# A change to a kernel

A Trainium2 kernel in raw Bass. Each change is traced through the code before it is run; then its result is given, and at the end why.

## The inputs

From the reference program:

~~~python
kernel_name = 'mk_pixart_resid_d4_seqx_r8_5d45a4'
~~~

The reference program's inputs, by name, type and shape:

~~~text
x: float32 [4, 512, 128]
cond_1024: float32 [4, 128]
ctx_1024: float32 [4, 77, 128]
mask_BxS_bf0: bool [4, 512]
mask_BxS2_bf0: bool [4, 77]
L0_xcond_q_mu: float32 [1, 1, 128]
L0_xcond_q_logsig: float32 [1, 1, 128]
L0_xcond_lnkv_g: float32 [128]
L0_xcond_lnkv_b: float32 [128]
L0_xcond_lnq_g: float32 [128]
L0_xcond_lnq_b: float32 [128]
L0_xcond_lnm_g: float32 [128]
L0_xcond_lnm_b: float32 [128]
L0_xcond_lnp_g: float32 [128]
L0_xcond_lnp_b: float32 [128]
L0_xcond_wk: float32 [128, 128]
L0_xcond_bk: float32 [128]
L0_xcond_wv: float32 [128, 128]
L0_xcond_bv: float32 [128]
L0_xcond_wq: float32 [128, 128]
L0_xcond_bq: float32 [128]
L0_xcond_wu: float32 [128, 128]
L0_xcond_bu: float32 [128]
L0_xcond_w1: float32 [128, 128]
L0_xcond_b1: float32 [128]
L0_xcond_w2: float32 [128, 128]
L0_xcond_b2: float32 [128]
L0_ffn_uzman_embeddings: float32 [8, 128]
L0_ffn_W1: float32 [8, 128, 512]
L0_ffn_b1: float32 [8, 512]
L0_ffn_W2: float32 [8, 512, 128]
L0_ffn_b2: float32 [8, 128]
L0_ffn_onbellek_durumu: float32 [8]
L1_xcond_ln1_w: float32 [128]
L1_xcond_ln1_b: float32 [128]
L1_xcond_ln2_w: float32 [128]
L1_xcond_ln2_b: float32 [128]
L1_xcond_Wq: float32 [1024, 128]
L1_xcond_Wkv: float32 [2048, 128]
L1_xcond_Wo: float32 [128, 1024]
L1_ffn_W1: float32 [8, 128, 512]
L1_ffn_W2: float32 [8, 512, 128]
L1_ffn_Wg: float32 [128, 8]
L1_ffn_bg: float32 [8]
L2_xcond_attn1_wq: float32 [128, 1024]
L2_xcond_attn1_wk: float32 [128, 1024]
L2_xcond_attn1_wv: float32 [128, 1024]
L2_xcond_attn1_wo: float32 [1024, 128]
L2_xcond_attn1_bo: float32 [128]
L2_xcond_attn2_wq: float32 [128, 1024]
L2_xcond_attn2_wk: float32 [128, 1024]
L2_xcond_attn2_wv: float32 [128, 1024]
L2_xcond_attn2_wo: float32 [1024, 128]
L2_xcond_attn2_bo: float32 [128]
L2_xcond_ff_w1: float32 [128, 1024]
L2_xcond_ff_b1: float32 [1024]
L2_xcond_ff_w2: float32 [512, 128]
L2_xcond_ff_b2: float32 [128]
L2_xcond_norm1_w: float32 [128, 256]
L2_xcond_norm1_b: float32 [256]
L2_xcond_norm2_w: float32 [128, 256]
L2_xcond_norm2_b: float32 [256]
L2_xcond_norm3_w: float32 [128, 256]
L2_xcond_norm3_b: float32 [256]
L2_ffn_gate_w: float32 [16, 128]
L2_ffn_gate_b: float32 [16]
L2_ffn_We1: float32 [16, 128, 64]
L2_ffn_be1: float32 [16, 64]
L2_ffn_We2: float32 [16, 64, 128]
L2_ffn_be2: float32 [16, 128]
L2_ffn_We3: float32 [16, 128, 64]
L2_ffn_be3: float32 [16, 64]
L2_ffn_ws1: float32 [128, 128]
L2_ffn_bs1: float32 [128]
L2_ffn_ws2: float32 [128, 128]
L2_ffn_bs2: float32 [128]
L2_ffn_ws3: float32 [128, 128]
L2_ffn_bs3: float32 [128]
L3_xcond_n1_w: float32 [6, 256, 128]
L3_xcond_n1_b: float32 [6, 256]
L3_xcond_n2_w: float32 [6, 256, 128]
L3_xcond_n2_b: float32 [6, 256]
L3_xcond_n3_w: float32 [6, 256, 128]
L3_xcond_n3_b: float32 [6, 256]
L3_xcond_qkv_w: float32 [6, 384, 128]
L3_xcond_so_w: float32 [6, 128, 128]
L3_xcond_cq_w: float32 [6, 128, 128]
L3_xcond_ck_w: float32 [6, 128, 128]
L3_xcond_cv_w: float32 [6, 128, 128]
L3_xcond_co_w: float32 [6, 128, 128]
L3_xcond_f1_w: float32 [6, 512, 128]
L3_xcond_f1_b: float32 [6, 512]
L3_xcond_f2_w: float32 [6, 128, 512]
L3_xcond_f2_b: float32 [6, 128]
L3_ffn_w_router: float32 [128]
L3_ffn_W1: float32 [128, 512]
L3_ffn_b1: float32 [512]
L3_ffn_W2: float32 [512, 128]
L3_ffn_b2: float32 [128]
~~~

## The kernel

This version passes the check below. Parts that the changes do not touch are left out, as marked.

~~~python
import numpy as np
from contextlib import ExitStack
import concourse.bass as bass
from concourse import mybir
from concourse.alu_op_type import AluOpType as ALU
F32 = mybir.dt.float32
BF = mybir.dt.bfloat16
I32 = mybir.dt.int32
U32 = mybir.dt.uint32
U8 = mybir.dt.uint8
ACT = mybir.ActivationFunctionType
AX = mybir.AxisListType.X
NB, NCTX, NL = 4, 77, 6
# ... lines 14 to 38 left out
    def __call__(self, key=None, free=()):
# ... lines 40 to 50 left out
    def at(self, key):
        return self.value(self.tab.get(key, 0))
# ... lines 53 to 55 left out
    def wait_ge(self, sem, value):
        if value > self.seen.get(sem.name, 0):
            self.e.wait_ge(sem, value)
            self.seen[sem.name] = value
class Use:
    known = False
    def __init__(self, ap, before=(), t=0.0, parts=None):
        self.ap, self.before, self.freed, self.t, self.parts = ap, before, [], t, parts
    def clear(self):
        r = []
        for u in self.before:
            if u.before:
                assert u.freed or not Use.known, "a buffer is taken whose use does not end"
                r += [s.value(n) for s, n in u.freed]
        return r
class Bufs:
    def __init__(self, aps):
        self.free = [Use(a) for a in aps]
    def ready(self, n):
        return sorted(u.t for u in self.free)[n - 1] if len(self.free) >= n else None
    def take(self):
        prev = min(self.free, key=lambda u: u.t)
        self.free.remove(prev)
        return Use(prev.ap, prev.parts or [prev])
    def give(self, u, t=0.0):
        u.t = t
        self.free.append(u)
# ... lines 83 to 86 left out
        u.parts = last
# ... lines 88 to 99 left out
        free = [k for k in range(len(self.aps)) if not self.held[k]]
# ... lines 101 to 104 left out
        u.at = (k,)
# ... lines 106 to 118 left out
        return min((t for t, _ in self.times()), default=None)
# ... lines 120 to 122 left out
        u.at = (k, k + 1)
# ... lines 124 to 137 left out
        u.at = (k,)
# ... lines 139 to 142 left out
class Want:
    def __init__(self, chain, bufs=(), after=0.0, bulk=False):
        self.chain, self.bufs, self.after, self.bulk = chain, bufs, after, bulk
        self.kind = "".join(step[0] for step in chain) + ("b" if bulk else "")
# ... lines 147 to 154 left out
        self.bias = o["bias"]
# ... lines 156 to 164 left out
    def emit(self, *step):
        self.order.append(step)
    def spawn(self, gen, owner=None):
        self.live.append([gen, None, None, owner])
# ... lines 169 to 235 left out
class Count:
    def then_inc(self, *a):
        return self
# ... lines 239 to 243 left out
    def value_load(self, *a, **k):
        return 0
def build(nc, d, out):
    ctx = ExitStack()
    with ctx:
        def sb(name, shape, dt=F32):
            return ctx.enter_context(nc.sbuf_tensor(name, shape, dt))[tuple(slice(None) for _ in shape)]
        T, A, V, G = (Sem(nc, ctx, n) for n in ("pe", "act", "dve", "pool"))
        chan = {}
        def D(name):
            if name not in chan:
                chan[name] = Sem(nc, ctx, name, 16)
            return chan[name]
# ... lines 257 to 263 left out
        RT = sb("RT", [128, 16])
# ... lines 265 to 267 left out
        EQS = sb("EQS", [128, 128])
        EN = sb("EN", [8, 132])
        ONB = sb("ONB", [128, 8])
# ... lines 271 to 273 left out
        wA = sb("wA", [128, WA_COLS])
        wB = sb("wB", [128, WB_COLS])
# ... lines 276 to 283 left out
        def view(area, cols):
            r, o = {}, 0
            for name, width in cols:
# ... lines 287 to 296 stand in the diff
            pass
# ... lines 298 to 301 left out
        slots = [[nc.dram_tensor(f"{n}{i}", (2944, 128), F32, kind="Internal").ap() for n in ("zslots", "yslots")] for i in range(2)]
# ... lines 303 to 323 left out
            c.ar = sb(n + "ar", [128, ARENA])
# ... lines 325 to 359 left out
        for c in cos:
            a, o = c.ar, [9712]
            def small(n, o=o, a=a):
                o[0] += n
# ... lines 364 to 378 stand in the diff
                r.over, r.upto = (wide[:, 64 * k:64 * k + 64].rearrange("p (a b) -> p a b", a=8) for k in range(2))
                r.past = wide[:, 0:8 * nk].rearrange("p (k e) -> p k e", k=nk)
                r.own, r.ids = own_[:, 0:nk], ids[:, 0:nk].bitcast(I32)
                r.blocks, r.ends, r.base = (share[:, 8 * k:8 * k + 8] for k in range(3))
                r.rank = rank.rearrange("p (t e) -> p t e", t=8)
# ... lines 384 to 390 stand in the diff
        for c in cos:
            e, o = Co(), [2300]
            def cut(n, o=o, a=c.ar):
# ... lines 394 to 398 left out
            e.y, e.z, e.zT, e.ring = cut4(512, 4), Bufs([cut4(512, 4)]), Bufs([cut(512)]), Bufs([cut(512)])
            e.st, e.mv, e.ve, e.rs, e.sm = cut4(24, 4), cut4(8, 4), cut(4), cut(4), cut4(768, 12)
# ... lines 401 to 406 stand in the diff
        cx = Co()
        cx.st, cx.mv = (cos[0].ar[:, o:o + 4 * k].rearrange("p (t d) -> p t d", t=4) for o, k in ((10000, 6), (10024, 2)))
        cx.ve, cx.rs = cos[0].ar[:, 10032:10036], cos[0].ar[:, 10036:10040]
# ... lines 410 to 433 left out
        for e in six:
            f, o = Co(), [4960 * (e.i // 2)]
            def own(n, o=o, a=cos[e.i % 2].ar):
# ... lines 437 to 472 left out
        def j4(ap, j, n=128):
            return ap[:, n * j:n * j + n]
        def bc4(ap):
            return ap.unsqueeze(1).to_broadcast([128, 4, ap.shape[1]])
# ... lines 477 to 484 left out
        ids = [0]
# ... lines 486 to 488 left out
        plan = Plan()
        emit, order = plan.emit, plan.order
# ... lines 491 to 519 left out
        first = {}
# ... lines 521 to 532 left out
        def stage0(c, b):
# ... lines 534 to 550 left out
            while "eqs" not in first:
                yield
            t = yield from do("s0d", c, z, chain=[("V", 1.4)], after=max(t, first["eqs"]))
            c.z.give(z, t)
            for it in range(3):
                k = uid()
                zt, key, tz = yield from ln_T(c, c.y, c.zT, t, None, None, "A")
                yield from do("s0base", c, ("base", k), w["bu"], chain=[("G", 1.3)], after=t)
                while b not in first:
# ... lines 560 to 629 left out
        def ahead(gates, rest, c):
# ... lines 631 to 637 left out
            plan.spawn(second(), c)
            yield from rest(c, c.i, *g)
# ... lines 640 to 650 stand in the diff
                    plan.spawn(init64(c), c)
# ... lines 652 to 654 left out
        def opening(c):
            yield from stage0(c, c.i)
            through(c.i)
            if c.i < 2:
                while "en" not in first:
# ... lines 660 to 666 stand in the diff
        def chain(c):
            for name, run in (("1", lambda: routed(c, "1")), ("2", lambda: both(stage2, c)),
# ... lines 669 to 678 left out
                if name not in begun:
                    begun[name] = c
# ... lines 681 to 694 stand in the diff
                        plan.spawn(init6())
                    elif name == "5":
                        emit("lay0", 1, "5")
        def attn64(c, w, q, qkey, segs, yb, tz, AO):
# ... lines 699 to 703 left out
            nk, nc_ = o, len(chunks)
# ... lines 705 to 865 left out
        def routed(c, name):
            r, n = c.route[name], uid()
            nk, nb = r.nk, (r.nk + 3) // 4
            got, slots, loaded, have = [], [], {}, {}
# ... lines 870 to 899 left out
            def shares(k, q, b, m, t):
                t = yield from do("s1h", q, m, r, n, k, chain=[("V", 1.4)], after=t)
                (u, h), t = yield Want([("T", .6), ("A", .6)], [banks, c.ring], t)
# ... lines 903 to 909 stand in the diff
            plan.spawn(gates(1, c.alt, 2 + c.i), c)
# ... lines 911 to 914 left out
            emit("rank", r, n, u)
            banks.give(u, t[1])
# ... lines 917 to 925 stand in the diff
                    for m in range(r.top):
# ... lines 927 to 944 left out
            def store(h, m, y, t):
# ... lines 946 to 948 left out
            for i in range(nk + 1):
                if i < nk:
# ... lines 951 to 953 left out
                    wb, zt = loaded[i][0], have[i // 4][0]
# ... lines 955 to 961 left out
                if i >= 1:
                    k = i - 1
                    h, wb, th = hs.pop(k)
                    end = k % 4 == 3 or k == nk - 1
# ... lines 966 to 989 left out
        def stage4(c, b):
# ... lines 991 to 999 left out
            zt, key, tz = yield from ln_T(c, y, c.zT, t, s, sh)
# ... lines 1001 to 1007 stand in the diff
                begun["4b"] = c
                emit("gate", ("w_w4b", "w4b"))
# ... lines 1010 to 1072 left out
        def ln6(c, t, scale, bias, by="G"):
# ... lines 1074 to 1313 left out
        plan.merge([stage6(c) for c in six] + [context6()], six)
        fence("6")
        def sync(e):
            w = Waits(e)
# ... lines 1318 to 1324 stand in the diff
                e.dma_start(X, d["x"]).then_inc(*D("ld_x")("x"))
                e.dma_start(CST, d["cst"]).then_inc(*D("ld_c")("c"))
                e.dma_start(wB[:, 0:d["w0"].shape[1]], d["w0"]).then_inc(*D("w_w0")("w0"))
                e.dma_start(MU8, d["mk"]).then_inc(*D("ld_m")("m"))
                e.dma_start(MROW, d["mrow"]).then_inc(*D("ld_r")("r"))
                e.dma_start(CTXT, d["ctxT"]).then_inc(*D("ld_t")("t"))
# ... lines 1331 to 1352 stand in the diff
                    w.wait_ge(*s)
                e.dma_start(x.ap[:, 0:m, :], r.ZD[512 * h:512 * h + 128 * m, :].rearrange("(k p) d -> p k d", p=128)
                            ).then_inc(*D(f"zl{r.i}_{h % 2}")(("zl", n, h)))
            def ysd(r, n, h, m, y):
                w.wait_ge(*V.at(("ye", n, h)))
                e.dma_start(r.YD[512 * h:512 * h + 128 * m, :].rearrange("(k p) d -> p k d", p=128),
                            y.ap[:, 0:128 * m].rearrange("p (k d) -> p k d", k=m)).then_inc(*D(f"ys{r.i}")(("ys", n), free=[y]))
            def lay0(l, f):
                for s in (T, A, V, G):
                    w.wait_ge(*s.at(("f", f)))
                e.dma_start(lay_at[l], d["lay"][l]).then_inc(*D(f"w_l{l}")(("lay", l)))
            def lay(l, ms):
                for m in ms:
                    w.wait_ge(*T.at(("fx2", m)))
                    w.wait_ge(*G.at(("yb", m)))
                e.dma_start(lay_at[l % 2], d["lay"][l]).then_inc(*D(f"w_l{l}")(("lay", l)))
            def lay7(ms):
                for m in ms:
                    w.wait_ge(*T.at(("fx2", m)))
                    w.wait_ge(*G.at(("yb", m)))
                e.dma_start(wB[:, 0:d["w7"].shape[1]], d["w7"]).then_inc(*D("w_w7")("w7"))
            def i6m():
                w.wait_ge(*D("st_m").at("m"))
                w.wait_ge(*V.at(("i64", 0)))
                for q in (T, A, V, G):
                    w.wait_ge(*q.at(("f", "4")))
                def fill(dst, rows, n):
                    e.dma_start(dst, ON2[rows, 0:n].unsqueeze(1).to_broadcast([rows.stop - rows.start, 32, n])
                                ).then_inc(*D("mk6")("mk"))
# ... lines 1382 to 1384 left out
                for b in range(4):
                    Q = six[b].QS.rearrange("p s (t q) -> p (s t) q", t=4)
                    K = six[b].KS.rearrange("p s (t q) -> p (s t) q", t=4)
                    for p in (0, 64):
                        fill(Q[p + 54:p + 55], slice(0, 1), 128)
                        e.dma_start(six[b].KS[p + 54:p + 55, :, :], MSCR[b:b + 1, 0:512].unsqueeze(1).to_broadcast([1, 8, 512])
                                    ).then_inc(*D("mk6")("mk"))
# ... lines 1392 to 1402 left out
            def rd(ch, n, a, ncol, S, runs, sfree, R):
# ... lines 1404 to 1409 left out
            def md(c, n0, h):
# ... lines 1411 to 1414 left out
            def mw(c, n0):
# ... lines 1416 to 1419 left out
            def rq(c, n0, g):
                w.wait_ge(*A.at(("rs", n0, g)))
                e.dma_start(c.Q16, c.R[0][0:97:32, :]).then_inc(*D(f"rq{c.i}")(("rq", n0, g)))
            def rw(c, n0, g):
                w.wait_ge(*V.at(("rv", n0, g)))
                e.dma_start(c.RD, c.Q16).then_inc(*D(f"rw{c.i}")(("rw", n0, g)))
            def rb(c, n0, g):
                w.wait_ge(*D(f"rw{c.i}").at(("rw", n0, g)))
                for p in range(2):
                    for h in range(2):
                        e.dma_start(c.R[p][64 - 64 * h:128 - 64 * h, :], c.RD[2 * p + h:2 * p + h + 1, :].to_broadcast([64, 512])
                                    ).then_inc(*D(f"rb{c.i}_{p}")(("rb", n0, g + p)))
            def store(b):
# ... lines 1433 to 1442 stand in the diff
# ... lines 1443 to 1446 left out
            def pre():
# ... lines 1448 to 1522 left out
            def gate_mm(c, n, zt, key, u, rhs, nr):
                w.wait_ge(*A.at(key))
                for s in u.clear():
                    w.wait_ge(*s)
                for j in range(4):
                    i = e.matmul(u.ap[:, nr * j:nr * j + nr], j4(zt.ap, j), rhs, start=True, stop=True)
                i.then_inc(*T(("gt", n)))
            def s1g(c, m, zt, key, u, r, n, k):
                w.wait_ge(*V.at("rt"))
# ... lines 1532 to 1538 stand in the diff
                    w.wait_ge(*V.at(("C", n, k)))
# ... lines 1540 to 1542 left out
                for k in range(1, 8):
                    e.matmul(u.ap[:, 8 * k:64], W1["ones"].bitcast(BF), r.CB[:, 0:64 - 8 * k], start=False, stop=k == 7, skip_group_check=True)
                for k in range(8):
# ... lines 1546 to 1551 stand in the diff
                for j in range(m):
# ... lines 1553 to 1574 stand in the diff
                C = smv(c, 5, 4, 8)
# ... lines 1576 to 1579 left out
                    i = e.transpose(j4(u.ap, j)[0:nr, :], C[:, j, :], IDN)
# ... lines 1581 to 1586 stand in the diff
                    i = e.matmul(j4(u.ap, j), j4(h.ap, j)[0:nr, :], rows, start=True, stop=True)
                i.then_inc(*T(("br2", n), free=[h]))
            def ex1(n, zt, z, key, w1, f, b1, u, h):
# ... lines 1590 to 1592 left out
                e.matmul(u.ap, w1, z, start=True, stop=True).then_inc(*T(("ex1", n), free=[zt] if zt else []))
# ... lines 1594 to 1902 left out
            def s7r(c, n, key, zt, u, prev):
# ... lines 1904 to 1906 left out
                e.matmul(u.ap, W7["wr"], zt.ap, start=True, stop=True).then_inc(*T(("s7r", n)))
            run(dict(gate=gate, fence=fence, pre=pre, cx2=cx2, ada=ada_, lnt=lnt, s0a=s0a, s0b=s0b, s0c=s0c, s0s=s0s, s0u=s0u,
                     s0w1=s0w1, s0w2=s0w2, en=en, s1g=s1g, s3g=s3g, s5g=s5g, br1=br1, br2=br2, ex1=ex1, ex2=ex2,
                     rank=rank, zbt=zbt, re1=re1, re2=re2, s2z=s2z, endz=endz, pq=pq, pk=pk, pv=pv, mx=mx, mxc=mxc, mt=mt, sc=sc, av=av, dv=dv, wo=wo, ff1=ff1,
                     ff2=ff2, s5t=s5t, s5e=s5e, s5f=s5f, s5o=s5o, lnt6=lnt6, rp=rp, v8=v8, vc=vc, m8=m8, m8c=m8c,
                     m8t=m8t, m8w=m8w, s8=s8, a8=a8, o8=o8, t8=t8, wo8=wo8, fx1=fx1, fx2=fx2, s7r=s7r, bar=bar))
        def scalar(e):
# ... lines 1914 to 1920 stand in the diff
# ... lines 1921 to 1926 left out
            def pre2():
                w.wait_ge(*D("w_w0").at("w0"))
                e.activation(EQS, W0["qls"], ACT.Exp).then_inc(*A("eqs"))
# ... lines 1930 to 1968 left out
            def re1(r, n, k, zt, wb, u, h, end):
                w.wait_ge(*T.at(("re1", n, k)))
                for s in h.clear():
                    w.wait_ge(*s)
                if r.name == "3":
# ... lines 1974 to 1980 stand in the diff
# ... lines 1981 to 1984 left out
                else:
                    e.activation(h.ap, u.ap, f, bias=b1).then_inc(*A(("h", n), free=[u]))
# ... lines 1987 to 2021 left out
            def ff1(c, m, i, zt, z, key, u, u2, hp, h):
# ... lines 2023 to 2025 left out
            def s5g(c, n, zt, key, u):
                lg = smv(c, 1, 4, 16)
# ... lines 2028 to 2034 left out
            def s5e(c, n, i, zt, key, ct, us, h):
                b1 = W5["be1"][:, i:i + 1] if i < 8 else W5["bs1"]
# ... lines 2037 to 2096 left out
        def vector(e):
            w = Waits(e)
            xs, rcs, mss = {}, {}, {}
            def gate(k):
# ... lines 2101 to 2106 left out
            def pre():
# ... lines 2108 to 2146 left out
            def s0b(c, n, u):
                w.wait_ge(*T.at(("s0b", n)))
                e.tensor_copy(c.ar[:, 240:240 + NCTX], u.ap[:, 0:NCTX]).then_inc(*V())
# ... lines 2150 to 2157 left out
                                ).then_inc(*V(("s0vw", n), free=[u]))
            def s0d(c, z):
                w.wait_ge(*A.at(("z", z.n)))
                w.wait_ge(*A.at("eqs"))
                e.tensor_tensor(c.y, z.ap, bc4(EQS), ALU.mult).then_inc(*V(free=[z]))
                w.wait_ge(*V.now())
                e.tensor_tensor(c.y, c.y, bc4(W0["qmu"]), ALU.add).then_inc(*V())
            def s0p(c, z):
                w.wait_ge(*A.at(("z", z.n)))
                e.tensor_tensor(c.y, z.ap, bc4(W0["lpg"]), ALU.mult).then_inc(*V(free=[z]))
                w.wait_ge(*V.now())
                e.tensor_tensor(c.y, c.y, bc4(W0["lpb"]), ALU.add).then_inc(*V())
# ... lines 2170 to 2197 left out
            def s0w2(c, k, h, u):
                w.wait_ge(*T.at(("s0w2", k)))
                w.wait_ge(*G.at(("base2", k)))
                e.tensor_tensor(c.y, v4(u.ap), v4(c.ar[:, 1700:2212]), ALU.add).then_inc(*V(free=[u]))
# ... lines 2202 to 2212 left out
            def ada1():
# ... lines 2214 to 2220 stand in the diff
                w.wait_ge(*G.at("enp"))
                e.tensor_scalar(EN[:, 130:131], EN[:, 129:130], 1e-8, None, ALU.add).then_inc(*V())
                w.wait_ge(*V.now())
# ... lines 2224 to 2231 stand in the diff
                g, n = v.shape[1], v.shape[2]
# ... lines 2233 to 2269 left out
            def s1h(c, m, r, n, k):
# ... lines 2271 to 2273 left out
                w1, w2 = (r.wt[q][:, 4 * k:4 * k + 4] for q in range(2))
# ... lines 2275 to 2284 left out
            def br2(c, b, n, u, h, rows, nr):
# ... lines 2286 to 2297 left out
                    e.tensor_tensor(B2, v4(acc.ap), bc4(W7["b2"]), ALU.add).then_inc(*V(free=[acc]))
# ... lines 2299 to 2356 left out
            def rv(c, n0, g):
                w.wait_ge(*D(f"rq{c.i}").at(("rq", n0, g)))
                e.reciprocal(c.Q16, c.Q16).then_inc(*V(("rv", n0, g)))
            def dm(c, n0, g, ao):
                w.wait_ge(*D(f"rb{c.i}_{g % 2}").at(("rb", n0, g)))
                w.wait_ge(*A.at(("ev", n0, g)))
                e.tensor_tensor(ao, ao, c.R[g % 2], ALU.mult).then_inc(*V(("dm", n0, g)))
            def wo(c, n0, g, wo_, u, yb, ao):
                w.wait_ge(*T.at(("wo", n0, g // 2)))
                w.wait_ge(*V.now())
                e.tensor_tensor(yb, yb, v4(u.ap), ALU.add).then_inc(*V(free=[u]))
# ... lines 2368 to 2378 stand in the diff
                w.wait_ge(*T.at(("rank", n)))
                e.tensor_tensor(r.over, bcE(u.ap[:, 64:72], 8), each(W1["over"], 8), ALU.is_gt).then_inc(*V())
                w.wait_ge(*V.now())
                e.tensor_reduce(r.blocks, r.over, AX, ALU.add).then_inc(*V())
                tt(r.upto, W1["upto"].rearrange("p (a b) -> p a b", a=8), each(r.blocks, 8), ALU.mult)
                w.wait_ge(*V.now())
                e.tensor_reduce(r.ends, r.upto, AX, ALU.add).then_inc(*V())
                tt(r.base, r.ends, r.blocks, ALU.subtract)
                w.wait_ge(*V.now())
                e.tensor_tensor(r.past, bcE(W1["block"][:, 0:r.nk], 8), each(r.ends, r.nk), ALU.is_ge).then_inc(*V())
                e.tensor_scalar(r.base, r.base, 128.0, None, ALU.mult).then_inc(*V())
                w.wait_ge(*V.now())
                e.tensor_reduce(r.own, r.past, AX, ALU.add).then_inc(*V())
                e.tensor_tensor(r.rank, u.ap[:, 0:64].rearrange("p (t n) -> p t n", t=8), each(r.base, 8), ALU.add).then_inc(*V(free=[u]))
                w.wait_ge(*V.now())
                e.tensor_scalar(r.ids, r.own, 7.0, None, ALU.min).then_inc(*V(("ids", n)))
                own = (r.over, r.upto)
# ... lines 2396 to 2403 left out
            def re2(r, n, k, h, wb, acc, y):
# ... lines 2405 to 2411 left out
            def ya(r, n, k):
# ... lines 2413 to 2424 left out
            def yb_(c, vec):
                w.wait_ge(*V.now())
                e.tensor_tensor(c.y, c.y, bc4(vec), ALU.add).then_inc(*V())
            def ff1(c, m, i, zt, z, key, u, u2, hp, h):
# ... lines 2429 to 2432 left out
                e.scalar_tensor_tensor(out=h, in0=u2.ap, scalar=W4F["b1"][:, i:i + 1], in1=c.T[:, i % 3, :],
                                       op0=ALU.add, op1=ALU.mult).then_inc(*V(("ffh", m, i), free=[u2]))
            def ff2(c, m, hs, hp, w2, u):
# ... lines 2436 to 2438 left out
            def sel():
                for q in (T, A, G):
                    w.wait_ge(*q.at(("f", "3")))
                e.tensor_copy(SEL.rearrange("p (e n) -> p e n", e=16), bcE(IDN[:, 0:16], 64)).then_inc(*V("sel"))
# ... lines 2443 to 2494 left out
                    e.tensor_tensor(h.ap, h.ap, us[2].ap, ALU.mult).then_inc(*V(("s5h", n, i), free=[us[2]]))
# ... lines 2496 to 2581 left out
            def s7c(c, j):
                SR, J1, EQ = c.T[:, 0, :], c.T[:, 1, :], c.T[:, 2, :]
# ... lines 2584 to 2607 left out
                lnz(cx, "ctx", CT, CZ, None, NCTX)
# ... lines 2609 to 2615 stand in the diff
            w = Waits(e)
            def fence(f):
                G.mark(("f", f))
            def zs(r, n, j, m):
                w.wait_ge(*D("st_z").at("z"))
                w.wait_ge(*V.at(("pos", n)))
                e.indirect_dma_start(out=r.ZD, out_offset=bass.IndirectOffsetOnAxis(ap=r.pos[m][:, j:j + 1], axis=0), in_=r.Z[:, j, :],
                                     in_offset=None).then_inc(*D(f"zs{r.i}")(("zs", n)))
            def yg(r, n, j, m):
                w.wait_ge(*D(f"ys{r.i}").at(("ys", n)))
                e.indirect_dma_start(out=r.G[m][:, j, :], out_offset=None, in_=r.YD,
                                     in_offset=bass.IndirectOffsetOnAxis(ap=r.pos[m][:, j:j + 1], axis=0)
                                     ).then_inc(*D(f"yg{r.i}_{j // 4}")(("yg", n, j // 4)))
            def bar(f):
                for s in (T, A, V, G):
                    w.wait_ge(*s.at(("f", f)))
            def pre():
# ... lines 2633 to 2674 left out
                e.tensor_tensor(S.ap, P0.ap if P0 else S.ap, P.ap, ALU.add).then_inc(*G(("S", n0, g), free=[P0, P] if P0 else [P]))
# ... lines 2676 to 2700 left out
                e.tensor_tensor(c.y, c.y, bc4(vec), ALU.add).then_inc(*G(("yb", m)))
            run(dict(zs=zs, yg=yg, fence=fence, pre=pre, ln=ln, cx0=cx0, pre2=pre2, lnb=lnb, s0base=s0base, en=en, s1g=s1g, sa=sa, bar=bar,
                     lng=lng, rp=rp, rps=rps, ybg=ybg))
        def run(steps):
            for name, *args in order:
                if name in steps:
                    steps[name](*args)
# ... lines 2708 to 2713 left out
        block = ctx.enter_context(nc.Block())
# ... lines 2715 to 2718 left out
        block.gpsimd(gpsimd)
CST_COLS = [("ident", 128), ("rope", 1024), ("condT", 4), ("first", 16), ("last", 8)]
# ... lines 2721 to 2728 stand in the diff
W5_COLS = [("gw", 16), ("gb", 16), ("We1", 1024), ("We3", 1024), ("We2", 1024), ("be1", 8), ("be3", 8),
           ("be2", 128), ("ws1", 128), ("ws3", 128), ("ws2", 128), ("bs1", 1), ("bs3", 1), ("bs2", 128)]
LAY_COLS = [(n, 256) for n in ("q", "k", "cq", "ck")] + [(n, 128) for n in ("v", "so", "cv", "co")] + \
# ... lines 2732 to 2738 stand in the diff
    return np.ascontiguousarray(np.broadcast_to(np.asarray(v).reshape(1, -1), (n, np.asarray(v).size)))
def _col(v):
    return np.asarray(v).reshape(-1, 128).T
def _pad(a):
    r = np.zeros((128, a.shape[1]), a.dtype)
    r[:a.shape[0]] = a
    return r
# ... lines 2746 to 2750 left out
def _pack(cols, parts):
    out = []
    for name, n in cols:
        a = np.asarray(parts[name])
        a = a.reshape(a.shape[0], -1)
        assert a.shape == (128, n), (name, a.shape, n)
        out.append(a)
    return np.ascontiguousarray(np.concatenate(out, axis=1))
def arrays_of(I):
# ... lines 2760 to 2777 left out
                                "first": _tile(np.arange(16, 0, -1, dtype=f)),
# ... lines 2779 to 2789 left out
    r["w0"] = _pack(W0_COLS, {
# ... lines 2791 to 2795 left out
        "lmb": _col(g("lnm_b")), "b1": _col(g("b1"))})
# ... lines 2797 to 2805 stand in the diff
                              "l2w": _col(g("ln2_w")), "l2b": _col(g("ln2_b"))})
    g = lambda n: I["L1_ffn_" + n]
# ... lines 2808 to 2817 stand in the diff
    r["w4a"] = _pack(W4A_COLS, at(1))
    r["w4b"] = _pack(W4A_COLS, at(2))
    r["w4f"] = _pack(W4F_COLS, {"w1": g("ff_w1"), "w2": _rows(g("ff_w2")), "b1": _col(g("ff_b1")), "b2": _tile(g("ff_b2"))})
# ... lines 2821 to 2845 left out
        "W2": _rows(g("W2")), "b2": _tile(g("b2")), "iota": _tile(np.arange(512, dtype=f)),
# ... lines 2847 to 2862 left out
~~~

## The check

Each version is built for the chip and then run in the instruction-level simulator with its race detector on. The run must end, and the outputs must be finite and agree with the reference within bounds. A version can fail by a data race, a semaphore race, a deadlock, NaN or inf, wrong values, a read of memory that it has not written, or a refusal by the build. The simulator fills memory that was never written with NaN and refuses most reads of bytes that still belong to an earlier tile. The race detector takes semaphore waits and drains, with what follows from them, as order. Queue order serves between TensorE's matmuls and transposes, except in the row-tile case below; on another engine it does not order a compute instruction's write after an earlier compute instruction's read, whatever the distance. It also counts as data races, when nothing orders them, two engines on one PSUM bank and 32-partition quadrant, reads included; two matmuls from different row tiles of one tiling mode into one bank and quadrant; and two Pool instructions in which different Q7 cores both read or both write the same 16 partitions, the cores being counted from each operand's start partition. A wait on an engine's compute instruction covers its earlier compute instructions. Most reads of SBUF or PSUM bytes last written under another tensor's name are refused, padding included.

## Change 1, to the kernel above

~~~diff
--- before.py
+++ after.py
@@ -287,10 +287,12 @@
                 r[name] = area[:, o:o + width]
                 o += width
             return r
-        W0, W1, W2 = view(wB, W0_COLS), view(wA[:, 7980:], W1_COLS), view(wB, W2_COLS)
-        W4A, W4B, W5, W7 = view(wA, W4A_COLS), view(wB, W4A_COLS), view(wA, W5_COLS), view(wB, W7_COLS)
+        W0, W1, W2 = view(wB, W0_COLS), view(wA[:, 8224:], W1_COLS), view(wB, W2_COLS)
+        W4A, W4B, W5, W7 = view(wB, W4A_COLS), view(wA, W4A_COLS), view(wB, W5_COLS), view(wA, W7_COLS)
+        W3 = view(wA[:, 8192:], W3_COLS)
+        WX = {"1": wA[:, 0:8224].rearrange("p (e n) -> p e n", e=8), "3": wA[:, 0:8192].rearrange("p (e n) -> p e n", e=8)}
         W4F = view(wA[:, 4224:], W4F_COLS)
-        lay_at = [wB[:, 0:LCOLS], wA[:, 0:LCOLS]]
+        lay_at = [wA[:, 0:LCOLS], wB[:, 0:LCOLS]]
         WL = [view(a, LAY_COLS) for a in lay_at]
         SEL = wA[:, 7200:8224]
         class Co:
@@ -364,15 +366,15 @@
                 return a[:, o[0] - n:o[0]]
             one, own_, slot, place, share = (small(n) for n in (128, 24, 16, 16, 32))
             ids, cb, wide, rank = small(24), small(32), small(184), small(64)
-            for name, top, nk, fourth in (("1", 2, 23, wA[:, 5896 + 1028 * c.i:6924 + 1028 * c.i]), ("3", 1, 15, a[:, 7432:8460])):
+            for name, top, nk in (("1", 2, 23), ("3", 1, 15)):
                 r = Co()
                 c.route[name] = r
                 r.i, r.name, r.top, r.nk = c.i, name, top, nk
                 r.Z = a[:, 0:1024].rearrange("p (t d) -> p t d", t=8)
                 r.G = [r.Z, a[:, 1024:2048].rearrange("p (t d) -> p t d", t=8)]
                 r.B = Bufs([a[:, o:o + 512].rearrange("p (k d) -> p k d", k=4) for o in (1024, 1536)])
-                r.wring = [a[:, o:o + 1028] for o in (2560, 5376, 6404)] + [fourth]
-                r.W, r.zT = Bufs(r.wring), Bufs([c.T[:, 0, :], c.T[:, 1, :]])
+                r.all, r.W = WX[name], Bufs([a[:, o:o + 516] for o in (2560, 5376, 6404, 7432)])
+                r.zT = Bufs([c.T[:, 0, :], c.T[:, 1, :]])
                 r.Y = Bufs([areas[c.i][:, 0:512], areas[c.i][:, 512:1024]])
                 r.O = [one[:, 64 * k:64 * k + 64].rearrange("p (t e) -> p t e", t=8) for k in range(2)]
                 r.CB = cb.bitcast(BF)
@@ -384,7 +386,7 @@
                 r.slot = [slot[:, 8 * k:8 * k + 8] for k in range(2)]
                 r.pos = [place[:, 8 * k:8 * k + 8].bitcast(U32) for k in range(2)]
                 r.wt = [c.sm[:, 8 + k, 0:8] for k in range(2)]
-                r.pack, r.wide = {"1": "x1", "3": "x3"}[name], {"1": 1028, "3": 1024}[name]
+                r.w2 = {"1": 516, "3": 512}[name]
                 r.f, r.table = {"1": (ACT.Gelu, "gelu"), "3": (ACT.Gelu_apprx_tanh, "tanh")}[name]
                 r.ZD, r.YD = c.ZD, c.YD
         four = list(cos)
@@ -401,6 +403,8 @@
             e.ar = cut(2300)
             four.append(e)
         c0 = cos[0]
+        W1E = view(c0.ar[:, 9200:], W1E_COLS)
+        B2 = EQS[0:8, :]
         MROW = c0.T[0:4, 2, 0:160].bitcast(U8)[:, 0:NKM]
         MROWB = c0.T[0:4, 2, 160:480].bitcast(BF)[:, 0:NKM]
         MSCR = nc.dram_tensor("mscr", (4, NKM), BF, kind="Internal").ap()
@@ -640,11 +644,12 @@
             while not got:
                 yield
             yield from rest(q, 2 + c.i, *got[0])
-        begun, done, quarter, zero, issued = {}, {}, [], set(), {"w1", "w2", "w4a", "w4f"}
+        begun, done, quarter, zero, issued = {}, {}, [], set(), {"x1", "w2"}
         def through(what):
             zero.add(what)
             if len(zero) == 5:
                 fence("0")
+                emit("load", "w1b", "EQ", "0")
                 emit("load", "w2", "wB", "0")
                 plan.stage("1")
                 for c in cos:
@@ -660,7 +665,7 @@
                     yield
                 c.work = ORDER["0"]["stagger"] + ORDER["1"]["apart"] * c.i
                 yield from chain(c)
-        PACK = {"1": "w1", "2": "w2", "3": "w1", "4": "w4a", "5": "w5"}
+        PACK = {"1": "x1", "2": "w2", "3": "x3", "4": "w4a", "5": "w5"}
         def loads(pack, area, f):
             yield from do("load", pack, area, f, chain=[("S", .4)], after=max(plan.clock[k] for k in "TAVG"))
             issued.add(pack)
@@ -681,14 +686,21 @@
                     if name != "1":
                         plan.stage(name)
                     emit("gate", ("w_" + PACK[name], PACK[name]))
+                    if name == "3":
+                        emit("gate", ("w_w3", "w3"))
                 c.work += ORDER[name].get("shift", 0.0) * c.i
                 yield from run()
                 done.setdefault(name, []).append(c)
                 if len(done[name]) == 2:
                     fence(name)
-                    if name == "2":
-                        plan.spawn(loads("w4b", "wB", "2"))
+                    if name == "1":
+                        emit("load", "w3", "w3", "1")
+                        plan.spawn(loads("x3", "x3", "1"))
+                    elif name == "2":
+                        plan.spawn(loads("w4a", "wB", "2"))
                     elif name == "3":
+                        plan.spawn(loads("w4b", "wA", "3"))
+                        plan.spawn(loads("w4f", "wF", "3"))
                         emit("sel")
                     elif name == "4":
                         emit("lay0", 0, "4")
@@ -903,7 +915,7 @@
                 emit("br1", q, m, u, h, 8)
                 banks.give(u, t[1])
                 (u,), t = yield Want([("T", .95), ("V", .69)], [banks], t[1])
-                emit("br2", q, b, m, u, h, W1["b2"][0:8, :], 8)
+                emit("br2", q, b, m, u, h, B2, 8)
                 banks.give(u, t[1])
                 c.ring.give(h, t[0])
                 ends.append(t[1])
@@ -917,9 +929,9 @@
             tp = t[1]
             def weights():
                 for k in range(nk):
-                    (wb,), t = yield Want([("S", .8)], [r.W], tp)
-                    emit("wl", r, n, k, wb)
-                    loaded[k] = wb, t[0] + 2.0
+                    (wb,), t = yield Want([("V", .65)], [r.W], tp)
+                    emit("wc", r, n, k, wb)
+                    loaded[k] = wb, t[0]
             def scatter():
                 t = tp
                 for j in range(8):
@@ -1001,7 +1013,7 @@
             quarter.append(c)
             if len(quarter) == 4:
                 emit("fence", "4a")
-                plan.spawn(loads("w5", "wA", "4a"))
+                plan.spawn(loads("w5", "wB", "4a"))
             while "w4b" not in issued or "w4f" not in issued:
                 yield
             if "4b" not in begun:
@@ -1318,7 +1330,10 @@
             def load(pack, area, f):
                 for s in (T, A, V, G):
                     w.wait_ge(*s.at(("f", f)))
-                o = {"wA": wA, "wB": wB, "wC": wA[:, 7168:], "wF": wA[:, 4224:]}[area]
+                if pack == "x3":
+                    e.dma_start(WX["3"], d["x3"].rearrange("e p n -> p e n")).then_inc(*D("w_x3")("x3"))
+                    return
+                o = {"wA": wA, "wB": wB, "wF": wA[:, 4224:], "EQ": B2, "w3": wA[:, 8192:]}[area]
                 e.dma_start(o[:, 0:d[pack].shape[1]], d[pack]).then_inc(*D("w_" + pack)(pack))
             def pre():
                 e.dma_start(CT, d["ctx"]).then_inc(*D("ld_ctx")("ctx"))
@@ -1331,22 +1346,14 @@
                 for lo, hi, a in AW:
                     e.dma_start(a, d["ada"][:, 128 * lo:128 * hi]).then_inc(*D("w_ada")("ada"))
                 e.dma_start(AB, d["ada"][:, 42 * 128:42 * 129]).then_inc(*D("w_ada")("ada"))
-                e.dma_start(wA[:, 7980:7980 + d["w1"].shape[1]], d["w1"]).then_inc(*D("w_w1")("w1"))
-                e.dma_start(wA[:, 0:4224], d["w4a"]).then_inc(*D("w_w4a")("w4a"))
-                e.dma_start(wA[:, 4224:5896], d["w4f"]).then_inc(*D("w_w4f")("w4f"))
+                e.dma_start(wA[:, 8224:8224 + d["w1"].shape[1]], d["w1"]).then_inc(*D("w_w1")("w1"))
+                e.dma_start(c0.ar[:, 9200:9200 + d["w1e"].shape[1]], d["w1e"]).then_inc(*D("w_w1")("w1"))
+                e.dma_start(WX["1"], d["x1"].rearrange("e p n -> p e n")).then_inc(*D("w_x1")("x1"))
                 w.wait_ge(*V.at("mrowb"))
                 e.dma_start(MSCR, MROWB).then_inc(*D("st_m")("m"))
                 for c in cos:
                     e.dma_start(c.ZD.rearrange("(k p) d -> k p d", p=128), d["none"].unsqueeze(0).to_broadcast([23, 128, 128])
                                 ).then_inc(*D("st_z")("z"))
-            def wl(r, n, k, wb):
-                w.wait_ge(*V.at(("ids", n)))
-                for s in wb.clear():
-                    w.wait_ge(*s)
-                x = e.value_load(r.ids[0:1, k:k + 1], min_val=0, max_val=7)
-                j = next(j for j, a in enumerate(r.wring) if a is wb.ap)
-                e.dma_start(wb.ap[:, 0:r.wide], d[r.pack][bass.ds(x, 1), :, :].rearrange("o p n -> (o p) n")
-                            ).then_inc(*D(f"wl{r.i}_{j}")(("wl", n, k)))
             def zl(r, n, h, m, x):
                 w.wait_ge(*D(f"zs{r.i}").at(("zs", n)))
                 for s in x.clear():
@@ -1433,10 +1440,11 @@
                 w.wait_ge(*V.at(("x7", b)))
                 o = out.rearrange("b (t p) e -> p b t e", p=128)
                 e.dma_start(o[:, b], xb(b)).then_inc(*D("st_o")("o"))
-            run(dict(load=load, pre=pre, wl=wl, zl=zl, ysd=ysd, lay0=lay0, lay=lay, lay7=lay7, i6m=i6m, rd=rd, md=md, mw=mw, rq=rq, rw=rw, rb=rb, out=store))
+            run(dict(load=load, pre=pre, zl=zl, ysd=ysd, lay0=lay0, lay=lay, lay7=lay7, i6m=i6m, rd=rd, md=md, mw=mw, rq=rq, rw=rw, rb=rb, out=store))
             w.wait_ge(*D("st_o").at("o"))
         def tensor(e):
             w = Waits(e)
+            own = {}
             def gate(k):
                 w.wait_ge(*D(k[0]).at(k[1]))
             def fence(f):
@@ -1532,7 +1540,7 @@
                 gate_mm(c, m, zt, key, u, RT, 16)
                 zt.freed.append((T, T.n))
             def s3g(c, m, zt, key, u, r, n, k):
-                gate_mm(c, m, zt, key, u, W1["wg"], 8)
+                gate_mm(c, m, zt, key, u, W3["wg"], 8)
                 zt.freed.append((T, T.n))
             def rank(r, n, u):
                 for k in range(2):
@@ -1546,6 +1554,9 @@
                     i = e.matmul(u.ap[:, 64:72], W1["ones"].bitcast(BF), r.CB[:, 8 * k:8 * k + 8], start=k == 0, stop=k == 7)
                 i.then_inc(*T(("rank", n)))
             def zbt(r, n, h, m, x, u, zt):
+                w.wait_ge(*V.at(("ids", n)))
+                for j in range(m):
+                    own[n, 4 * h + j] = e.value_load(r.ids[0:1, 4 * h + j:4 * h + j + 1], min_val=0, max_val=7)
                 w.wait_ge(*D(f"zl{r.i}_{h % 2}").at(("zl", n, h)))
                 for s in u.clear():
                     w.wait_ge(*s)
@@ -1553,22 +1564,22 @@
                     i = e.transpose(j4(u.ap, j), x.ap[:, j, :], IDN)
                 i.then_inc(*T(("zbt", n, h), free=[x]))
             def re1(r, n, k, zt, wb, u, h, end):
-                j = next(j for j, a in enumerate(r.wring) if a is wb.ap)
                 w.wait_ge(*A.at(("zb", n, k // 4)))
-                w.wait_ge(*D(f"wl{r.i}_{j}").at(("wl", n, k)))
+                w.wait_ge(*V.at(("wc", n, k)))
                 for s in u.clear():
                     w.wait_ge(*s)
                 for j in range(4):
                     i = e.matmul(j4(u.ap, j), j4(wb.ap, j), j4(zt.ap, k % 4), start=True, stop=True)
-                i.then_inc(*T(("re1", n, k), free=[zt] if end else []))
+                i.then_inc(*T(("re1", n, k), free=[zt, wb] if end else [wb]))
             def re2(r, n, k, h, wb, acc, y):
                 w.wait_ge(*A.at(("re1", n, k)))
                 if k % 4 == 0:
                     for s in acc.clear():
                         w.wait_ge(*s)
                 for j in range(4):
-                    i = e.matmul(j4(acc.ap, k % 4), j4(h.ap, j), j4(wb.ap, 4 + j), start=j == 0, stop=j == 3)
-                i.then_inc(*T(("re2", n, k), free=[h, wb]))
+                    w2 = r.all[:, bass.ds(own[n, k], 1), r.w2 + 128 * j:r.w2 + 128 * j + 128].rearrange("p e n -> p (e n)")
+                    i = e.matmul(j4(acc.ap, k % 4), j4(h.ap, j), w2, start=j == 0, stop=j == 3)
+                i.then_inc(*T(("re2", n, k), free=[h]))
             def s5g(c, n, zt, key, u):
                 gate_mm(c, n, zt, key, u, W5["gw"], 16)
             def br1(c, n, u, h, nr):
@@ -1581,6 +1592,7 @@
                 i.then_inc(*T(("br1", n)))
             def br2(c, b, n, u, h, rows, nr):
                 w.wait_ge(*A.at(("br1", n)))
+                w.wait_ge(*D("w_w1b").at("w1b"))
                 for s in u.clear():
                     w.wait_ge(*s)
                 for j in range(4):
@@ -1914,7 +1926,7 @@
             w = Waits(e)
             def gate(k):
                 w.wait_ge(*D(k[0]).at(k[1]))
-                if k[0] != "w_w1":
+                if k[0] != "w_x1":
                     w.wait_ge(*V.at("ada"))
             def fence(f):
                 A.mark(("f", f))
@@ -1974,7 +1986,7 @@
                     e.activation(h.ap, u.ap, r.f).then_inc(*A(("re1", n, k), free=[u]))
                     return
                 for j in range(4):
-                    i = e.activation(j4(h.ap, j), j4(u.ap, j), r.f, bias=wb.ap[:, 1024 + j:1025 + j])
+                    i = e.activation(j4(h.ap, j), j4(u.ap, j), r.f, bias=wb.ap[:, 512 + j:513 + j])
                 i.then_inc(*A(("re1", n, k), free=[u, wb]))
             def ex1(n, zt, z, key, w1, f, b1, u, h):
                 w.wait_ge(*T.at(("ex1", n)))
@@ -2214,7 +2226,7 @@
                 w.wait_ge(*V.now())
                 e.tensor_scalar(ADA[:, 0:21, :], ADA[:, 0:21, :], 1.0, None, ALU.add).then_inc(*V("ada"))
             def en(u):
-                E = W1["E"][0:8, :]
+                E = W1E["E"][0:8, :]
                 w.wait_ge(*D("w_w1").at("w1"))
                 e.scalar_tensor_tensor(out=EN[:, 0:128], in0=E, scalar=1.0, in1=E, op0=ALU.mult, op1=ALU.mult,
                                        accum_out=EN[:, 128:129]).then_inc(*V("en0"))
@@ -2224,8 +2236,8 @@
                 e.reciprocal(EN[:, 131:132], EN[:, 130:131]).then_inc(*V())
                 w.wait_ge(*V.now())
                 e.tensor_scalar(EN[:, 0:128], E, EN[:, 131:132], None, ALU.mult).then_inc(*V("en"))
-                e.tensor_scalar(ONB, W1["onb"], 0.1, None, ALU.mult).then_inc(*V())
-                e.tensor_copy(RT[:, 0:8], W1["ET"]).then_inc(*V())
+                e.tensor_scalar(ONB, W1E["onb"], 0.1, None, ALU.mult).then_inc(*V())
+                e.tensor_copy(RT[:, 0:8], W1E["ET"]).then_inc(*V())
                 w.wait_ge(*T.at("en"))
                 e.tensor_copy(RT[:, 8:16], u.ap[:, 0:8]).then_inc(*V("rt", free=[u]))
             def first_max(v, oh, mx_, m2, prio):
@@ -2368,11 +2380,17 @@
             def s3g(c, m, zt, key, u, r, n, k):
                 lg, C = smv(c, 2, 4, 8), r.O[0][:, 4 * k:4 * k + 4, :]
                 w.wait_ge(*T.at(("gt", m)))
-                e.tensor_tensor(lg, u.ap[:, 0:32].rearrange("p (t n) -> p t n", t=4), bc4(W1["bg"]), ALU.add
+                e.tensor_tensor(lg, u.ap[:, 0:32].rearrange("p (t n) -> p t n", t=4), bc4(W3["bg"]), ALU.add
                                 ).then_inc(*V(free=[u]))
                 first_max(lg, C, c.sm[:, 0, 24:28], c.sm[:, 0, 28:32], cc["first"][:, 8:16])
                 w.wait_ge(*V.now())
                 e.tensor_copy(r.CB[:, 32 * k:32 * k + 32].rearrange("p (t n) -> p t n", t=4), C).then_inc(*V(("C", n, k)))
+            def wc(r, n, k, wb):
+                w.wait_ge(*V.at(("ids", n)))
+                for s in wb.clear():
+                    w.wait_ge(*s)
+                x = e.value_load(r.ids[0:1, k:k + 1], min_val=0, max_val=7)
+                e.tensor_copy(wb.ap[:, 0:r.w2], r.all[:, bass.ds(x, 1), 0:r.w2].rearrange("p e n -> p (e n)")).then_inc(*V(("wc", n, k)))
             def rank(r, n, u):
                 def each(v, k):
                     return v.unsqueeze(1).to_broadcast([128, k, v.shape[1]])
@@ -2609,7 +2627,7 @@
             run(dict(gate=gate, fence=fence, bar=bar, pre=pre, pre3=pre3, pre4=pre4, cx0=cx0, cx1=cx1, ln=ln, lnz=lnz, s0a=s0a,
                      s0b=s0b, s0c=s0c, s0d=s0d, s0p=s0p, s0s=s0s, s0u=s0u, s0w2=s0w2, xadd=xadd, ada=ada_, ada1=ada1,
                      en=en, s1g=s1g, s1h=s1h, br2=br2, ex2=ex2, i64=i64, s2z=s2z, mx=mx, mxc=mxc, ms=ms, rv=rv, dm=dm,
-                     wo=wo, s3g=s3g, rank=rank, re2=re2, ya=ya, yb=yb_, ff1=ff1, ff2=ff2, sel=sel, s5g=s5g, s5h=s5h, s5e=s5e, s5o=s5o, mk6=mk6,
+                     wo=wo, s3g=s3g, wc=wc, rank=rank, re2=re2, ya=ya, yb=yb_, ff1=ff1, ff2=ff2, sel=sel, s5g=s5g, s5h=s5h, s5e=s5e, s5o=s5o, mk6=mk6,
                      rp=rp, m8=m8, m8c=m8c, m8t=m8t, m8w=m8w, o8=o8, wo8=wo8, fx2=fx2,
                      s7r=s7r, s7c=s7c, s7w=s7w))
         def gpsimd(e):
@@ -2721,8 +2739,9 @@
 ADA_COLS = [("w", 42 * 128), ("b", 42)]
 W0_COLS = [(n, 128) for n in ("wk", "wv", "wqT", "wu", "w1", "w2", "bu", "b2", "lpg", "lpb", "qmu", "qls")] + \
     [("cond", 512)] + [(n, 1) for n in ("kvg", "kvb", "bk", "bv", "lqg", "lqb", "bq", "lmg", "lmb", "b1")]
-W1_COLS = [("ET", 8), ("E", 128), ("b2", 128), ("onb", 8), ("wg", 8), ("bg", 8), ("over", 8), ("upto", 64), ("block", 23),
-           ("before", 64), ("ones", 64)]
+W1_COLS = [("over", 8), ("upto", 64), ("block", 23), ("before", 64), ("ones", 64)]
+W1E_COLS = [("ET", 8), ("E", 128), ("onb", 8)]
+W3_COLS = [("wg", 8), ("bg", 8)]
 W2_COLS = [("wq", 1024), ("wk", 1024), ("wv", 1024), ("wo", 1024), ("l1w", 1), ("l1b", 1), ("l2w", 1), ("l2b", 1)]
 W4A_COLS = [("wq", 1024), ("wk", 1024), ("wv", 1024), ("wo", 1024), ("bo", 128)]
 W4F_COLS = [("w1", 1024), ("w2", 512), ("b1", 8), ("b2", 128)]
@@ -2732,7 +2751,7 @@
     [("f1", 512), ("f2", 512), ("f1b", 4), ("f2b", 128)]
 W7_COLS = [("wr", 128), ("W1", 512), ("b1", 4), ("W2", 512), ("b2", 128), ("iota", 512), ("idx", 4)]
 LCOLS = sum(n for _, n in LAY_COLS)
-WA_COLS = 7980 + sum(n for _, n in W1_COLS)
+WA_COLS = 8224 + sum(n for _, n in W1_COLS)
 WB_COLS = max(sum(n for _, n in c) for c in (W0_COLS, W2_COLS, W4A_COLS, W5_COLS))
 ARENA = 10900
 def _tile(v, n=128):
@@ -2797,9 +2816,10 @@
     exp1 = lambda w: w.transpose(1, 0, 2).reshape(128, -1)
     g = lambda n: I["L0_ffn_" + n]
     E = g("uzman_embeddings")
-    parts = {"ET": E.T, "E": _pad(E), "b2": _pad(g("b2")), "onb": _tile(g("onbellek_durumu"))}
+    r["w1e"] = _pack(W1E_COLS, {"ET": E.T, "E": _pad(E), "onb": _tile(g("onbellek_durumu"))})
+    r["w1b"] = np.ascontiguousarray(g("b2"))
     inner = lambda w: w.reshape(8, 4, 128, 128).transpose(0, 2, 1, 3).reshape(8, 128, 512)
-    r["x1"] = np.ascontiguousarray(np.concatenate([g("W1"), inner(g("W2")), g("b1").reshape(8, 4, 128).transpose(0, 2, 1)], axis=2))
+    r["x1"] = np.ascontiguousarray(np.concatenate([g("W1"), g("b1").reshape(8, 4, 128).transpose(0, 2, 1), inner(g("W2"))], axis=2))
     g = lambda n: I["L1_xcond_" + n]
     r["w2"] = _pack(W2_COLS, {"wq": g("Wq").T, "wk": g("Wkv")[:1024].T, "wv": g("Wkv")[1024:].T,
                               "wo": _crossed(g("Wo").T), "l1w": _col(g("ln1_w")), "l1b": _col(g("ln1_b")),
@@ -2808,10 +2828,10 @@
     r["x3"] = np.ascontiguousarray(np.concatenate([g("W1"), inner(g("W2"))], axis=2))
     r["none"] = np.zeros((128, 128), f)
     halves = lambda a: np.ascontiguousarray((a.astype(f).view(np.uint32) >> 16).astype(np.uint16)).view(f)
-    parts.update({"wg": g("Wg"), "bg": _tile(g("bg")), "over": _tile(128.0 * np.arange(8, dtype=f)),
+    r["w3"] = _pack(W3_COLS, {"wg": g("Wg"), "bg": _tile(g("bg"))})
+    r["w1"] = _pack(W1_COLS, {"over": _tile(128.0 * np.arange(8, dtype=f)),
                   "upto": _tile(np.tril(np.ones((8, 8), f))), "block": _tile(np.arange(23, dtype=f)),
                   "before": halves(np.triu(np.ones((128, 128), f), 1)), "ones": halves(np.ones((128, 128), f))})
-    r["w1"] = _pack(W1_COLS, parts)
     g = lambda n: I["L2_xcond_" + n]
     at = lambda k: {"wq": g(f"attn{k}_wq"), "wk": g(f"attn{k}_wk"), "wv": g(f"attn{k}_wv"),
                     "wo": _crossed(g(f"attn{k}_wo")), "bo": _tile(g(f"attn{k}_bo"))}
~~~

### Trace

1. The hunks in order.
 - Views: W1 moves to wA 8224; W4A, W4B, W5 and W7 swap between wA and wB; W3 and WX are new; `lay_at` swaps.
 - Route: the `wring` of 1028-column slots becomes four 516-column slots; `r.all` and `r.w2` are new.
 - W1E goes into c0.ar at 9200; B2 is EQS[0:8].
 - Plan: `w1b`, `w3`, `x3`, `w4a`, `w4b`, `w4f` and `w5` loads; `PACK`; the w3 gate; `weights` emits `wc`.
 - Sync: the `load` areas and the `pre` loads change, and `wl` is removed.
 - Tensor: `own`, `zbt` value loads, `re1` waits on `wc`, `re2` reads `r.all` at a register offset, `br2` waits for w1b.
 - Scalar: gate name and bias column 512.
 - Vector: W1E and W3 operands, and the new `wc`.
 - Host: column lists, WA_COLS and the packs.

2. Space. The old W1 is 8+128+128+8+8+8+8+64+23+64+64 = 511, so WA_COLS was 8491. The new W1 is 8+64+23+64+64 = 223, giving 8447. wA shrinks by 44 columns. The longest WX is 8·1028 = 8224, which ends where W1 starts. WX["3"] ends at 8192, and W3 takes 8192:8208, below W1. No overlap while both are live.

3. Packs. x1 is now W1 (512), b1 (4), W2 (512). `wc` copies 0:516, the bias is read at 512+j, and `re2` reads from `r.w2 + 128 * j`, which is 516..1027 for j up to 3. x3 has W1 (512) and W2 (512) with `r.w2` 512. The offsets agree.

4. Is a `wb` slot overwritten while it is in use? `wc` waits on `wb.clear()`. In "1" the frees come from `re1` on TensorE (`free=[zt, wb]` or `[wb]`) and on ScalarE (`free=[u, wb]`). In "3" only TensorE reads the slot. Trip k=0 fills slot 0; trip 4 may reuse it after those counts; trip 22 is alike. `re1` waits `V.at(("wc", n, k))`. Closed.

5. Register offsets. `zbt` on TensorE waits `V.at(("ids", n))` before it loads h's ids. For nk=23, h=5 holds three, so own[n,20..22] exist before `re2` with k=20..22. `wc` waits on the same key. `r.all` on TensorE is behind the stage gate on `w_x1` or `x3`. The second operand has dim 0 as the partitions and one row of 128 columns, which is legal.

6. Do the W1 reads still have a wait, now that the gate names `x1`? Vector's `en` waits `D("w_w1").at("w1")`. `w_w1` is incremented by two DMAs under one key, so the last increment gives the full count. TensorE's `s1g` waits `V.at("rt")`, which follows. Closed. W1E at 9200:9344 lies below the small area that starts at 9712; some of the other cuts are left out, so that range is not fully shown.

7. B2 over EQS. The w1b load waits on all four engines' fence "0", after the `s0d` reads. `br2` waits on `w_w1b`. Closed.

8. SEL over 7200:8224 overwrites the tail of x3 and all of w3. `sel` waits on T, A and G fence "3"; Vector's reads in `wc` lead through `re1` on TensorE to that fence. Closed. The w4b and w4f loads into wA also wait on every engine's fence "3". The w4a load into wB waits on fence "2", after W2's use.

9. The swapped areas, load by load. `w4a` goes to "wB", matching W4A. `w4b` goes to "wA", matching W4B; `w4f` goes to "wF". `w5` goes to "wB", matching W5, after fence "4a". `lay0` and `lay` use `lay_at`, so layers 0, 2 and 4 now land in wA and 1, 3 and 5 in wB. `lay0(0, "4")` comes after W4B and W4F, and `lay0(1, "5")` after W5. These agree.

10. Who loads W7? The diff makes it `view(wA, W7_COLS)`. Its loader is `lay7`, which lies between two Sync hunks and is untouched: `e.dma_start(wB[:, 0:d["w7"].shape[1]], d["w7"])`. The width is 128+512+4+512+128+512+4 = 1800 columns. So w7 is written to wB 0:1800, and TensorE's `s7r` reads `W7["wr"]` from wA 0:128, where layer 4's columns were last put. Those bytes are written, under the name wA, so that read is not of unwritten memory; it yields finite, wrong weights.

11. What does the stray write meet in wB? NL is 6, so layer 5 is in `lay_at[1]`, now wB. `lay7(ms)` waits only on `fx2` and `yb` of `ms`, the same form as `lay(l, ms)`, whose target is the area of layer l−2. Before the change wB held layer 4, and the load could go as soon as layer 4's readers were done, with layer 5 safe in wA. The call that supplies `ms` is left out. If `ms` are layer 4's keys, as the old area requires at the least and the shared form suggests, then nothing orders the write after layer 5's reads of wB 0:1800 (q, k, cq, ck and more). Nor does `lay7` wait for layer 5's own DMA into wB; the Trainium skill's DMA page says that two DMAs on one queue are not ordered in their writes. That is a DMA write against unordered TensorE reads.

12. If `ms` were layer 5's keys, the write would be ordered and only the wrong W7 values would remain.

13. Weighing. The slots, offsets, gates and fences of the expert path hold. The W7 view and its loader part ways on every schedule. With the early prefetch that the code's form suggests, the forecast is a data race on wB between the w7 load and layer 5's reads, met before the values can be compared; wrong values are the second possibility.

Verdict before the run: it fails with a data race (chance of passing: 4 in 100).

### Result

The version deadlocked.

~~~text
DeadlockException: Deadlock detected!
simulate(): machine quiescent with 52 timeline(s) still parked — deadlock:
  core 0 I-2091: parked on SemWait { wait: SyncWait { sync_type: semaphore, id: 116, ant_name: Some("s_w_w1b0"), wait_mode: sem_ge_imm, wait_value: Some(16), wait_reg: None }, receive_overhead_ns: 29 }
  core 0 I-24087: parked on SemWait { wait: SyncWait { sync_type: semaphore, id: 113, ant_name: Some("s_pe0"), wait_mode: sem_ge_imm, wait_value: Some(110), wait_reg: None }, receive_overhead_ns: 8 }
[cut]
~~~

## Trying a fix

I-2091 waits for 16 on `s_w_w1b0`, the wait the change put into `br2`. Its load waits for fence "0" on all engines, emitted only when `zero` holds five entries. But `opening` lets the first two chains enter stage 1 once "en" exists, so TensorE can meet `br2` before its own fence "0": a cycle that step 7 missed. I-24087's 110 on `s_pe0` likely follows. Dropping the fence would overwrite EQS while later `s0d` steps read it. b2 therefore needs rows dead by stage 1: `EN[:, 0:128]` has eight partitions and is finished at `T.at("en")`, so the load goes at the end of `pre`. Step 10's slip is mended too: `lay7` must fill wA, where W7 now lies and layer 4 is the old occupant.

~~~diff
--- before.py
+++ after.py
@@ -405,5 +405,4 @@
         c0 = cos[0]
         W1E = view(c0.ar[:, 9200:], W1E_COLS)
-        B2 = EQS[0:8, :]
         MROW = c0.T[0:4, 2, 0:160].bitcast(U8)[:, 0:NKM]
         MROWB = c0.T[0:4, 2, 160:480].bitcast(BF)[:, 0:NKM]
@@ -650,5 +649,4 @@
             if len(zero) == 5:
                 fence("0")
-                emit("load", "w1b", "EQ", "0")
                 emit("load", "w2", "wB", "0")
                 plan.stage("1")
@@ -916,5 +914,5 @@
                 banks.give(u, t[1])
                 (u,), t = yield Want([("T", .95), ("V", .69)], [banks], t[1])
-                emit("br2", q, b, m, u, h, B2, 8)
+                emit("br2", q, b, m, u, h, EN[:, 0:128], 8)
                 banks.give(u, t[1])
                 c.ring.give(h, t[0])
@@ -1334,5 +1332,5 @@
                     e.dma_start(WX["3"], d["x3"].rearrange("e p n -> p e n")).then_inc(*D("w_x3")("x3"))
                     return
-                o = {"wA": wA, "wB": wB, "wF": wA[:, 4224:], "EQ": B2, "w3": wA[:, 8192:]}[area]
+                o = {"wA": wA, "wB": wB, "wF": wA[:, 4224:], "w3": wA[:, 8192:]}[area]
                 e.dma_start(o[:, 0:d[pack].shape[1]], d[pack]).then_inc(*D("w_" + pack)(pack))
             def pre():
@@ -1355,4 +1353,6 @@
                     e.dma_start(c.ZD.rearrange("(k p) d -> k p d", p=128), d["none"].unsqueeze(0).to_broadcast([23, 128, 128])
                                 ).then_inc(*D("st_z")("z"))
+                w.wait_ge(*T.at("en"))
+                e.dma_start(EN[:, 0:128], d["w1b"]).then_inc(*D("w_w1b")("w1b"))
             def zl(r, n, h, m, x):
                 w.wait_ge(*D(f"zs{r.i}").at(("zs", n)))
@@ -1378,5 +1378,5 @@
                     w.wait_ge(*T.at(("fx2", m)))
                     w.wait_ge(*G.at(("yb", m)))
-                e.dma_start(wB[:, 0:d["w7"].shape[1]], d["w7"]).then_inc(*D("w_w7")("w7"))
+                e.dma_start(wA[:, 0:d["w7"].shape[1]], d["w7"]).then_inc(*D("w_w7")("w7"))
             def i6m():
                 w.wait_ge(*D("st_m").at("m"))
~~~

The b2 load now depends only on the "en" step, which precedes every stage 1 chain and whose inputs come from loads already issued in `pre`, so the cycle is gone. No space is added, and `lay7` again replaces layer 4. The risks are a left-out later use of EN, another user of the c0.ar range at 9200, and faults in the left-out stage 4 or 6 lines that the deadlock hid. A pass is more likely than not. Chance of passing: 77 in 100.

The patched version failed with a semaphore race.

~~~text
SemaphoreRace: DVE (I-31725) waits for semaphore $125 s_ys10 >= 48, which can be met by SP (I-116) (incremented it to 48) and also by SP (I-118) (incremented it to 64): on hardware the wait may pass after either.
~~~

### A second try, on top of the first

The deadlock is gone; a fault behind it shows. `s_ys10` is the channel `ys1`, which counts every `ysd` of one core. I-116 is the third store (48), I-118 the fourth (64). I-31725 on DVE waits for 48, likely in `re2` before it refills the Y slot of store 2 for store 4. Store 3 uses the other slot and waits only for `("ye", n, 3)`, so it may be in flight with store 2, its increments after neither that wait nor store 2's. The change removed `wl`, whose SP waits on `wb.clear()` likely stood between such stores and ordered them by accident. Each of the two slots needs its own channel, as `zl` has by `h % 2`: store h+2 then follows DVE's wait for store h. `yg` must wait for both.

~~~diff
--- before.py
+++ after.py
@@ -1364,5 +1364,5 @@
                 w.wait_ge(*V.at(("ye", n, h)))
                 e.dma_start(r.YD[512 * h:512 * h + 128 * m, :].rearrange("(k p) d -> p k d", p=128),
-                            y.ap[:, 0:128 * m].rearrange("p (k d) -> p k d", k=m)).then_inc(*D(f"ys{r.i}")(("ys", n), free=[y]))
+                            y.ap[:, 0:128 * m].rearrange("p (k d) -> p k d", k=m)).then_inc(*D(f"ys{r.i}_{h % 2}")(("ys", n), free=[y]))
             def lay0(l, f):
                 for s in (T, A, V, G):
@@ -2641,5 +2641,6 @@
                                      in_offset=None).then_inc(*D(f"zs{r.i}")(("zs", n)))
             def yg(r, n, j, m):
-                w.wait_ge(*D(f"ys{r.i}").at(("ys", n)))
+                for p in range(2):
+                    w.wait_ge(*D(f"ys{r.i}_{p}").at(("ys", n)))
                 e.indirect_dma_start(out=r.G[m][:, j, :], out_offset=None, in_=r.YD,
                                      in_offset=bass.IndirectOffsetOnAxis(ap=r.pos[m][:, j:j + 1], axis=0)
~~~

With two Y slots taken in turn, a store's next increment on its channel follows DVE's wait for the slot's previous store, so no foreign increment can meet that wait. `yg` waits for the last count of both channels, six stores in "1" and four in "3". Two more semaphores are used where eight `wl` channels went. The risks are slots not taken in strict turn and faults in later stages that this race still hides. Chance of passing: 72 in 100.

The patched version passed the check.

The pass shows that the first cycle and the semaphore race are gone; no run tested the `lay7` hunk alone, and the patched version was not run on a chip. Both faults are cured, but the change's placing of b2 over EQS is given up.

"of one core" is false: `D(f"ys{r.i}")` is per chain, by `c.i`. The first try's "depends only on the "en" step" is too strong: the b2 load also stands in the Sync queue behind the wait of `pre` for `V.at("mrowb")`. The reader of the count 48, the ordering by `wl` and slots taken in turn are guesses at left-out lines, as is EN's idleness after "en".

## Why change 1 failed

First fault: an in-order queue must not wait for an event that needs its own later instructions. The code supplies both halves: `load` waits for fence "0" on T, A, V and G, and `opening` enters `chain(c)` with no printed wait for the other entries in `zero`. Before the change `br2` read `W1["b2"]`, loaded by `pre` behind no fence.

Second fault: a DMA's increment that a `>=` wait did not count is safe when it is ordered after the wait, or after the increments that the wait counted. A channel shared by stores from two Y slots gives neither by itself. Any protection before the change had to come from other waits in the program; that `wl` gave it rests on left-out lines. The Trainium skill's DMA page gives the same rule in its own form: one semaphore per in-flight slot, not one per stream.

A chip would likely hang on the first fault too (not run): the Trainium skill's hang page names unsatisfiable semaphore waits as a cause.

The trace in hindsight. Step 7 went wrong. It closed with "`br2` waits on `w_w1b`. Closed.", testing only that the write follows the old reads and the new read follows the write. It did not ask whether fence "0" precedes each `br2` on TensorE. Step 13 repeated the error in saying that the "gates and fences of the expert path hold".

Step 1 listed that "`wl` is removed", but no step asked which waits left SP with it, or looked at the `ysd` channel. The second run failed there.

Steps 10 and 11 found a real mismatch: W7 viewed in wA, loaded to wB. The patched version does not have it, since `lay7` now writes `wA[:, 0:d["w7"].shape[1]]`. Its effect was not seen in a run, as the deadlock came first. The race in step 11 rested on an unprinted `ms`; step 13 still ranked it above the wrong values, which did not depend on `ms`. The sums recount correctly: 511, 223, 8447 and 1800.

To carry over. When a load moves behind an all-engine fence and an engine gains a wait for it, check that no such wait can stand before that engine's own fence mark in program order, especially where stages are staggered. When a step is removed from a queue, check what its waits ordered for the steps that stay, above all where transfers in flight share a semaphore.
